# A change to a kernel

A Trainium2 kernel in raw Bass. Each change is traced through the code before it is run; then its result is given, and at the end why.

## The inputs

From the reference program:

~~~python
kernel_name = 'mk_adaln_attn_ffn_d1_seqx_r8_b8c92d'
~~~

The reference program's inputs, by name, type and shape:

~~~text
x: float32 [128, 32, 512]
cond_128: float32 [128, 128]
fside_S_0: float32 [32]
L0_cond_W0: float32 [128, 128]
L0_cond_b0: float32 [128]
L0_cond_W1: float32 [128, 128]
L0_cond_b1: float32 [128]
L0_cond_W2: float32 [128, 8]
L0_cond_b2: float32 [8]
L0_cond_weight: float32 [8, 32, 32, 1]
L0_cond_bias_k: float32 [8, 32]
L0_attn_in_proj_w: float32 [10304, 512]
L0_attn_conv_weight: float32 [6144, 4]
L0_attn_conv_bias: float32 [6144]
L0_attn_dt_bias: float32 [64]
L0_attn_A_log: float32 [64]
L0_attn_D: float32 [64]
L0_attn_norm_weight: float32 [4096]
L0_attn_out_proj_w: float32 [512, 4096]
L0_cond2_weight: float32 [32, 8, 9]
L0_cond2_c_weight: float32 [32, 128]
L0_ffn_qweight: int32 [8, 512, 16]
L0_ffn_lut4: float32 [512, 16]
L0_ffn_lut8: float32 [512, 256]
L0_ffn_bias: float32 [512]
~~~

## The kernel

This version passes the check below. Parts that the changes do not touch are left out, as marked.

~~~python
from contextlib import ExitStack
import concourse.bass as bass
from concourse import mybir
F32 = mybir.dt.float32
F32R = mybir.dt.float32r
I32 = mybir.dt.int32
U8 = mybir.dt.uint8
ALU = mybir.AluOpType
ACT = mybir.ActivationFunctionType
AX = mybir.AxisListType
ds = bass.ds
P = 128
NB, L, DM = 128, 32, 512
TOK = NB * L
BLK = 512
NBLK = TOK // BLK
TT = BLK // P
BT = P // L
KC = DM // P
H, HP, NS, G = 64, 64, 128, 8
INNER = H * HP
GN = G * NS
CONV = INNER + 2 * GN
HG = H // G
GI = INNER // G
CT = GI // P
TAPS = 4
EPS = 1e-5
NEXP = 8
NCODE = 256
OT = DM // P
NIT = G * NBLK
NW4, NW8 = 15, 17
NLOW = 16
KW = 9
R = 4
NQ = (KW - 1 + R - 1) // R + 1
MW = P + NQ - 1
CG = 8
NSQ = 2
NCBQ = KW * R
MASK_T2 = 64.0 * 64.0 * (1.0 + 2.0 ** -23)
DECAY_FLOOR = -200.0
LOGA_CAP = 85.0
PASSES = ((0, 0), (0, 1), (1, 0))
NCV = 2 + CT
NPJ_ALL = NCV + CT
NWC = NCV + CT + KC
SEGB = TT * HG * L // 512
NSTAGE = 4
PREP = 8
NLD, NLD2 = 10, 4
TOP = 163808
WT_BYTES = 4 * NPJ_ALL * 2 * DM
HT_BYTES = 4 * 2 * KC * BLK
# ... lines 56 to 58 left out
CTX_AT = X2_AT + 4 * TT * DM
BIAS_AT = CTX_AT + 4 * TOK
PROJ_BANK = (0, 1, 2, 0, 1, 2, 0, 1, 2, 0)
class Shared:
    pass
def stage1(nc, a, sh):
    with ExitStack() as ctx:
        def sb(name, shape, dt=F32):
            return ctx.enter_context(nc.sbuf_tensor(name, shape, dt))
        def sem(name):
            return ctx.enter_context(nc.semaphore(name))
# ... lines 70 to 111 left out
        p_mlp = ctx.enter_context(nc.psum_tensor("p_mlp", [P, 512], F32))
        p_agg = sh.p_cv
        p_wdt = ctx.enter_context(nc.psum_tensor("p_wdt", [P, 512], F32))
        p_h = [ctx.enter_context(nc.psum_tensor(f"p_h{u}", [P, 512], F32)) for u in range(2)] + p_agg
        p_dt = [ctx.enter_context(nc.psum_tensor(f"p_dt{u}", [P, 512], F32)) for u in range(2)]
# ... lines 117 to 145 left out
        def by_position(plane):
            return plane.rearrange("p t (w s k) -> p t w k s", s=8, k=4)
        with nc.Block() as block:
# ... lines 149 to 157 left out
                def load_x(j, u):
                    sp.dma_start(xb[u][:, :, :], x_blk[ds(j, 1)].rearrange("o p t d -> p (o t) d")).then_inc(s_x[u], 16)
# ... lines 160 to 169 left out
                def store_phases(j, u):
                    sp.wait_ge(s_xp, j + 1)
                    sp.dma_start(acc_v[ds(j, 1)].rearrange("o p t d -> p (o t) d"),
                                 xp[u][:, :, :, :].rearrange("p t r m -> p t (r m)")).then_inc(s_xst[u], 16)
# ... lines 174 to 238 left out
            def _(pe):
                pe.wait_ge(s_ld, 16 * NLD)
                pe.wait_ge(s_const, 2)
                pe.transpose(p_mlp[:, 0:NB], cond[:, :], sh.ident[:, :])
                pe.transpose(p_mlp[:, NB:NB + L], cw[:, :], sh.ident[0:L, 0:L]).then_inc(s_pe, 1)
                pe.wait_ge(s_dve, 2)
                pe.matmul(p_mlp[:, 256:256 + NB], w0[:, :], cond_t[:, :], start=True, stop=True).then_inc(s_pe, 1)
                pe.matmul(p_h[0][:, 0:L], cond_t[:, :], cw_t[:, :], start=True, stop=True).then_inc(s_pe, 1)
                pe.wait_ge(s_act, 1)
                pe.matmul(p_mlp[:, 384:384 + NB], w1[:, :], h1[:, :], start=True, stop=True).then_inc(s_pe, 1)
                pe.wait_ge(s_act, 2)
                pe.matmul(p_mlp[:, 192:192 + NEXP], h2[:, :], w2[:, :], start=True, stop=True).then_inc(s_pe, 1)
                pe.wait_ge(s_dve, 6)
                pe.transpose(p_agg[0][0:NEXP, 0:NB], att[:, :], sh.ident[:, :]).then_inc(s_pe, 1)
                pe.wait_ge(s_dve, 7)
                for u in range(2):
                    pe.matmul(p_agg[u][:, :], att_t[:, :], experts[:, u * 512:(u + 1) * 512], start=True, stop=True)
                pe.matmul(p_mlp[:, 208:208 + L], att_t[:, :], bias_k[:, :], start=True, stop=True).then_inc(s_pe, 1)
                pe.wait_ge(s_ld2, 16 * NLD2)
                for k in range(KC):
# ... lines 259 to 262 left out
                def turn_dt(j, u):
                    pe.wait_ge(s_dtsp, j + 2)
                    pe.wait_ge(s_dt, j + 1)
                    for t in range(TT):
                        ins = pe.transpose(p_dtT[u][:, t * H:(t + 1) * H], dt_t[:, ds(j * BLK + t * P, P)], sh.ident[0:H, 0:H])
                    ins.then_inc(s_dtT, 1)
                def pair_of_blocks(jj, first):
                    def mix_chunk(u, k):
                        j = 2 * jj + u
                        pe.wait_ge(s_lo, KC * j + k + 1)
                        for t in range(TT):
                            pe.matmul(p_h[k][:, t * P:(t + 1) * P], xb[u][:, t, k * P:(k + 1) * P],
                                      mix[:, ds(TT * j + t, 1), :].rearrange("p o n -> p (o n)"),
                                      start=(t == 0), stop=False, skip_group_check=True)
                        pe.matmul(p_h[k][:, :], ones_row[:, :], aggb_row[:, ds(BLK * j, BLK)],
                                  start=False, stop=True, skip_group_check=True).then_inc(s_hp, 1)
                    def dt_block(u):
                        j = 2 * jj + u
                        pe.wait_ge(s_lo, KC * (j + 1) + KC)
                        pe.wait_ge(s_dtpos, j + 1)
                        for n, (l, r) in enumerate(PASSES):
                            for k in range(KC):
                                ins = pe.matmul(p_dt[u][0:H, :], wdt_t[:, l, k, :], ht[u][:, r, k, :],
                                                start=(n == 0 and k == 0), stop=(n == 2 and k == KC - 1))
                        ins.then_inc(s_dtp, 1)
# ... lines 288 to 329 left out
                def softplus_log(j, u):
                    act.wait_ge(s_dtp, j + 1)
                    act.wait_ge(s_dtsp, j + 1)
                    act.activation(sp_e[:, :], p_dt[u][0:H, :], ACT.Abs, bias=dtb[:, :]).then_inc(s_dtabs, 1)
                    act.wait_ge(s_dtabs, j + 1)
                    act.activation(sp_e[:, :], sp_e[:, :], ACT.Exp, scale=-1.0).then_inc(s_dtexp, 1)
                    act.wait_ge(s_dtexp, 2 * j + 1)
                    act.activation(sp_e[:, :], sp_e[:, :], ACT.Ln, bias=1.0).then_inc(s_dtexp, 1)
                def high_pair(jj, first):
                    for u in range(2):
                        act.wait_ge(s_hst[u], 16 * jj + 16)
                        act.wait_ge(s_dtpos, 2 * jj + u + 1)
                        for k in range(KC):
                            act.wait_ge(s_hp, KC * (2 * jj + u) + k + 1)
                            act.activation(ht[u][:, 0, k, :], p_h[k][:, :], ACT.Copy).then_inc(s_hi, 1)
                        if not (first and u == 0):
                            softplus_log(2 * jj + u - 1, 1 - u)
# ... lines 347 to 358 left out
            def _(dve):
                bit_words = bits[:, :, :, :].rearrange("p n t i -> p (n t i)").bitcast(I32)
                WORDS = OT * DM // 4
                def take_bits():
                    v = bit_words.rearrange("p (n t w s) -> p n t w s", n=8, t=OT, s=8)
                    for s in range(8):
                        ins = dve.tensor_scalar(v[:, :, :, :, s], qw[:, :, :, :].rearrange("p t n w -> p n t w"), s,
                                                byte_ones[:, :].bitcast(I32), ALU.logical_shift_right, ALU.bitwise_and)
                    ins.then_inc(s_bits, 1)
# ... lines 368 to 376 left out
                dve.wait_ge(s_dve, 3)
                dve.tensor_reduce(nmax[:, :], logit[:, :], axis=AX.X, op=ALU.max, negate=True).then_inc(s_dve, 1)
                dve.wait_ge(s_act, 3)
                dve.reciprocal(erec[:, :], esum[:, :]).then_inc(s_dve, 1)
                dve.wait_ge(s_dve, 5)
                dve.tensor_scalar(att[:, :], att[:, :], erec[:, :], None, ALU.mult).then_inc(s_dve, 1)
                dve.wait_ge(s_pe, 6)
                dve.tensor_copy(att_t[:, :], p_agg[0][0:NEXP, 0:NB]).then_inc(s_dve, 1)
# ... lines 385 to 406 left out
                dve.tensor_scalar(sh.mask0[:, :, :].rearrange("p t (w k s) -> p t w k s", s=8, k=4), by_position(bits[:, 0, :, :]), -1.0, None,
                                  ALU.mult).then_inc(s_bits, 1)
                def join_high_bits():
                    for b in (5, 6, 7):
# ... lines 411 to 423 left out
                dve.wait_ge(s_neg, 3)
                dve.tensor_scalar(sh.neg_a[:, :], sh.neg_a[:, :], -1.0, None, ALU.mult).then_inc(s_neg, 1)
                dve.wait_ge(s_bits, 3)
                dve.wait_ge(s_lutx, 2)
                dve.wait_ge(s_plane, 3)
                def keep_dt(j):
                    dve.wait_ge(s_dtT, j + 1)
                    dve.tensor_copy(sh.dt[:, TT * j:TT * (j + 1), :].rearrange("p t h -> p (t h)"), p_dtT[j % 2][:, 0:TT * H]).then_inc(s_dt, 1)
                def softplus(j, u):
                    blk = dt_t[:, ds(BLK * j, BLK)]
                    dve.wait_ge(s_dtabs, j + 1)
                    dve.tensor_scalar(blk, p_dt[u][0:H, :], dtb[:, :], 0.0, ALU.add, ALU.max).then_inc(s_dtpos, 1)
                    dve.wait_ge(s_dtexp, 2 * j + 2)
                    dve.wait_ge(s_dtpos, j + 3)
                    dve.tensor_tensor(blk, blk, sp_e[:, :], ALU.add).then_inc(s_dtsp, 1)
                def low_pair(jj):
                    def pair(n, dst, done=0):
                        if NW4 * jj + done:
                            dve.wait_ge(s_w4, NW4 * jj + done)
                        dve.tensor_scalar(dst.bitcast(I32), sh.mask0[:, jj, :], lut4[:, jj, 2 * n + 1:2 * n + 2].bitcast(I32),
                                          lut4[:, jj, 2 * n:2 * n + 1].bitcast(I32), ALU.bitwise_and, ALU.bitwise_xor).then_inc(s_w4, 1)
                    def join(b, dst, src, done):
                        dve.wait_ge(s_w4, NW4 * jj + done)
                        dve.copy_predicated(dst, sh.low_bits[:, b, jj, :], src).then_inc(s_w4, 1)
                    def low_part(u, k):
                        dve.wait_ge(s_hi, KC * (2 * jj + u) + k + 1)
                        dve.tensor_tensor(ht[u][:, 1, k, :], p_h[k][:, :], ht[u][:, 0, k, :].bitcast(F32), ALU.subtract).then_inc(s_lo, 1)
# ... lines 451 to 490 left out
def stage2(nc, a, sh):
    with ExitStack() as ctx:
        def sb(name, shape, dt=F32):
            return ctx.enter_context(nc.sbuf_tensor(name, shape, dt))
        def sem(name):
            return ctx.enter_context(nc.semaphore(name))
# ... lines 497 to 504 left out
        xc = sb("xc", [P, NCV, BLK])
# ... lines 506 to 510 left out
        adts = sb("adts", [P, 2, TT * HG], F32R)
        segr = sb("segr", [P, 2, TT * HG, L], F32R)
        decay = y[:, CT // 2:, :].rearrange("p c n -> p (c n)").rearrange("p (t h l) -> p t h l", t=TT, h=HG)
        cbm = sb("cbm", [P, TT, P])
        dtx = sb("dtx", [P, TT, GI])
        m = nc.alloc_sbuf_tensor_at("m", [P, HG, TT, P], F32, offset=gy_at)
        rv = sb("rv", [P, TT])
        r = sb("r", [P, TT])
        leaf = stage[2:] + [sb(f"leaf8_{n}", [P, DM]) for n in range(2)]
        here = sb("here", [P, DM], U8)
        warm = sb("warm", [P, 1])
        bank = sh.p_cv + [ctx.enter_context(nc.psum_tensor(f"bank{n}", [P, 512], F32)) for n in range(2, 8)]
        XT, SEG, CB, YB, OUT, SSQ, NEXT = (3, 4), (5, 7), 6, (6, 7), (2, 3, 4, 5), 6, (5, 1)
        s_stage = [sem(f"s2_stage{n}") for n in range(NSTAGE)]
        s_wps = sem("s2_wps")
        s_whi = sem("s2_whi")
        s_wlo = sem("s2_wlo")
        s_raw = [sem(f"s2_raw{u}") for u in range(2)]
        s_nps = sem("s2_nps")
        s_nhi = sem("s2_nhi")
        s_nlo = sem("s2_nlo")
        s_nst = sem("s2_nst")
        s_wt = [sem(f"s2_wt{n}") for n in range(NCV + CT)]
        s_wot = sem("s2_wot")
        s_cvp = sem("s2_conv_params")
# ... lines 536 to 539 left out
        s_proj = sem("s2_proj")
        s_tap = sem("s2_tap")
        s_cvstep = sem("s2_cvstep")
        s_conv = sem("s2_conv")
        s_silu = sem("s2_silu")
        s_z = sem("s2_z")
# ... lines 546 to 548 left out
        s_exp = sem("s2_exp")
        s_xt = sem("s2_xt")
        s_dtx = sem("s2_dtx")
        s_cb = sem("s2_cb")
        s_cbm = sem("s2_cbm")
        s_yp = sem("s2_yp")
        s_y = sem("s2_y")
# ... lines 556 to 561 left out
        s_rv = sem("s2_rv")
# ... lines 563 to 567 left out
        NCP, NDP = 6, 3
        NPJ = NCV + CT
        with nc.Block() as block:
# ... lines 571 to 574 left out
            def load_conv_params(g, queue):
                for lo, n, c0 in ((0, 1, INNER + g * NS), (1, 1, INNER + GN + g * NS), (2, CT, g * GI)):
                    queue.dma_start(cvw[:, lo:lo + n, :], cw[ds(c0, n * P), :].rearrange("(c p) k -> p c k", p=P)).then_inc(s_cvp, 16)
                    queue.dma_start(cvb[:, lo:lo + n], cb[ds(c0, n * P), :].rearrange("(c p) o -> p (c o)", p=P)).then_inc(s_cvp, 16)
            def load_d_norm(g, queue):
                for u in range(2):
                    queue.dma_start(dsk[u * HP:(u + 1) * HP, :], d_v[u, ds(g, 1), :].to_broadcast([HP, CT])).then_inc(s_dnp, 16)
                queue.dma_start(nw[:, :], nw_v[ds(g, 1)].rearrange("o p c -> p (o c)")).then_inc(s_dnp, 16)
            @block.sync
            def _(sp):
# ... lines 585 to 587 left out
                def load_h(j):
                    sp.dma_start(ht[:, :, :, :].rearrange("p a k n -> p (a k n)").bitcast(F32), sh.h_d[j]).then_inc(s_ht, 16)
                w_out_v = w_out.rearrange("(m r) i -> r m i", r=R)
                def rows_of(n, g):
                    if n >= NPJ:
                        return w_out_v[n - NPJ, :, ds(g * GI, GI)]
                    first = ([2 * INNER + g * NS, 2 * INNER + GN + g * NS] + [INNER + g * GI + c * P for c in range(CT)]
                             + [g * GI + c * P for c in range(CT)])
                    return w_in[ds(first[n], P), :]
                def next_chunks(j):
                    return 2 + j, (j % 2 if j < NBLK - KC else NPJ + j - (NBLK - KC))
                def load_raw(g, j):
                    for u, n in enumerate(next_chunks(j)):
                        sp.dma_start(stage[u][:, :], rows_of(n, g)).then_inc(s_raw[u], 16)
                def step(g, j, last):
# ... lines 603 to 612 left out
                    if turn:
                        for n in range(NPJ - 1):
# ... lines 615 to 617 left out
                            if n == NCV:
                                sp.wait_ge(s_conv, NCV * (it + 1))
                                load_conv_params(nxt, sp)
                    if over:
# ... lines 622 to 629 left out
                    if not last:
                        sp.wait_ge(s_nlo, 2 * it + 2)
                        for u, n in enumerate(next_chunks(j)):
                            sp.dma_start(sh.wt_d[ds(g, 1), n].rearrange("o p n -> p (o n)"),
# ... lines 634 to 671 left out
            def _(pool):
# ... lines 673 to 682 left out
                for s in range(R):
                    rows = slice(s * L, (s + 1) * L)
                    same = sh.gmask[rows, rows].rearrange("p (g o) -> p g o", o=CG)
                    for q in range(NQ):
                        for r_out in range(R):
                            k = R * q + s - r_out
                            if 0 <= k < KW:
                                pool.tensor_tensor(sh.cbq[rows, q, r_out, :].rearrange("p (g o) -> p g o", o=CG),
                                                   sh.cbn[rows, :, k].unsqueeze(1).to_broadcast([L, L // CG, CG]), same,
                                                   ALU.mult).then_inc(sh.s_cbq, 1)
                pool.wait_ge(sh.s_cbq, NCBQ)
                with pool.Fori(0, NIT) as it:
                    for half in range(2):
                        pool.wait_ge(s_adt, 4 * it + 3 + half)
                        pool.wait_ge(s_seg, SEGB * it + SEGB)
                        pool.tensor_tensor(segr[:, half, :, :], adts[:, half, :].bitcast(F32).unsqueeze(2).to_broadcast([P, TT * HG, L]),
                                           sh.mask_le[:, :].unsqueeze(1).to_broadcast([P, TT * HG, L]), ALU.mult).then_inc(s_segr, 1)
                    pool.wait_ge(s_rv, it + 2)
                    pool.tensor_tensor(r[:, :], rv[:, :], sh.neg_half[:, 0:TT], ALU.pow).then_inc(s_r, 1)
                pool.memset(sh.x2p0[:, :, 0:1], 0.0).then_inc(sh.s_halo, 1)
                pool.memset(sh.x2p0[:, :, 1 + P:], 0.0).then_inc(sh.s_halo, 1)
            @block.tensor
            def _(pe):
# ... lines 706 to 715 left out
                def attend(g, j, prepare):
                    it = NBLK * g + j
                    def project(n):
                        pe.wait_ge(s_wt[n], 16 * g + 16)
                        pb = bank[PROJ_BANK[n]]
                        for q, (l, rr) in enumerate(PASSES):
                            for k in range(KC):
                                ins = pe.matmul(pb[:, :], wt[:, n, l, k, :], ht[:, rr, k, :],
                                                start=(q == 0 and k == 0), stop=(q == 2 and k == KC - 1))
                        ins.then_inc(s_proj, 1)
                    def turn_x(t):
                        for c in range(CT):
                            ins = pe.transpose(bank[XT[t % 2]][:, c * P:(c + 1) * P], xc[:, 2 + c, t * P:(t + 1) * P], sh.ident[:, :])
                        ins.then_inc(s_xt, 1)
                    def scan(c):
                        for t in range(TT):
                            if c == 0:
                                pe.wait_ge(s_dtx, TT * it + t + 1)
                            for u in range(2):
                                h = 2 * c + u
                                ins = pe.matmul(bank[YB[c % 2]][u * HP:(u + 1) * HP, t * P:(t + 1) * P], dtx[:, t, h * HP:(h + 1) * HP],
                                                m[:, h, t, :], start=True, stop=True)
                        ins.then_inc(s_yp, 1)
                    pe.wait_ge(s_ht, 16 * it + 16)
                    for n in range(NCV):
                        if n == 0:
                            pe.wait_ge(s_z, CT * it + CT)
                        elif n == 2:
                            pe.wait_ge(s_acc, TT * it + 1)
                        elif n >= 3:
                            pe.wait_ge(s_conv, NCV * it + n - 2)
                        project(n)
                    pe.wait_ge(s_segr, 2 * it + 4)
                    pe.wait_ge(s_acc, TT * it + TT)
                    pe.wait_ge(s_y, CT * it + CT)
                    for q in range(SEGB):
                        for half in range(2):
                            ins = pe.matmul(bank[SEG[q]][:, :], sh.mask_gtr[:, :],
                                            segr[:, half, q * 2 * HG:(q + 1) * 2 * HG, :].rearrange("p h l -> p (h l)"),
                                            start=(half == 0), stop=(half == 1))
                        ins.then_inc(s_seg, 1)
                    pe.wait_ge(s_conv, NCV * it + 4)
                    project(NCV)
                    pe.wait_ge(s_silu, NCV * it + 2)
                    pe.wait_ge(s_rv, it + 1)
                    for t in range(TT):
                        ins = pe.matmul(bank[CB][:, t * P:(t + 1) * P], xc[:, 0, t * P:(t + 1) * P], xc[:, 1, t * P:(t + 1) * P],
                                        start=True, stop=True)
                    ins.then_inc(s_cb, 1)
                    for c in (1, 2):
                        pe.wait_ge(s_conv, NCV * it + 4 + c)
                        project(NCV + c)
                        for t in (2 * c - 2, 2 * c - 1):
                            if c == 1:
                                pe.wait_ge(s_silu, NCV * it + NCV)
                            else:
                                pe.wait_ge(s_dtx, TT * it + t - 1)
                            turn_x(t)
                    for u in range(2 if prepare else 0):
                        pe.wait_ge(s_raw[u], 16 * it + 16)
                        if u == 0:
                            pe.wait_ge(s_exp, SEGB * it + 1)
                        else:
                            pe.wait_ge(s_z, CT * it + CT + 2)
                        for k in range(KC):
                            ins = pe.transpose(bank[NEXT[u]][:, k * P:(k + 1) * P], stage[u][:, k * P:(k + 1) * P], sh.ident[:, :])
                        ins.then_inc(s_nps, 1)
                    pe.wait_ge(s_cbm, it + 1)
                    scan(0)
                    pe.wait_ge(s_exp, SEGB * it + SEGB)
                    scan(1)
                    pe.wait_ge(s_z, CT * it + CT + 1)
                    project(NCV + 3)
                    for c in (2, 3):
                        pe.wait_ge(s_y, CT * it + CT + c - 1)
                        scan(c)
                    pe.wait_ge(s_z, CT * it + CT + 3)
                    if prepare:
                        pe.wait_ge(s_nlo, 2 * it + 2)
                    pe.wait_ge(s_dtx, TT * it + TT)
                    pe.wait_ge(s_wot, 16 * KC * g + 16 * KC)
                    for c in range(CT):
                        if c == CT - 1:
                            pe.wait_ge(s_y, CT * it + CT + 3)
                            pe.wait_ge(s_sqsum, (CT - 1) * (it + 1))
                            for t in range(TT):
# ... lines 802 to 814 left out
                with pe.Fori(0, NBLK) as j:
                    attend(G - 1, j, False)
                pe.wait_ge(s_z, CT * NIT + CT)
                pe.wait_ge(sh.s_cbq, NCBQ)
                pe.wait_ge(sh.s_halo, 2)
                pe.wait_ge(sh.s_x2p[0][0], 16 * R)
                for t in range(2):
                    conv2(pe, bank[t], sh.x2p0, sh.cbq, t).then_inc(sh.s_cv, 1)
            @block.scalar
            def _(act):
# ... lines 825 to 827 left out
                for n in range(NWC):
                    act.wait_ge(s_wps, n + 1)
                    if n < NPJ:
                        act.activation(wt[:, n, 0, :, :].rearrange("p k c -> p (k c)"), bank[n % PREP][:, :], ACT.Copy).then_inc(s_whi, 1)
                    else:
                        k = n - NPJ
                        act.activation(wot[:, 0, :, k * P:(k + 1) * P], bank[n % PREP][:, :].rearrange("p (c d) -> p c d", c=CT),
                                       ACT.Copy).then_inc(s_whi, 1)
                def attend(g, j, prepare):
                    it = NBLK * g + j
                    def silu(n):
                        act.wait_ge(s_conv, NCV * it + n + 1)
                        act.activation(xc[:, n, :], xc[:, n, :], ACT.Silu).then_inc(s_silu, 1)
                    def gate(c):
                        act.wait_ge(s_proj, NPJ * it + NCV + c + 1)
                        act.activation(z[:, c, :], bank[PROJ_BANK[NCV + c]][:, :], ACT.Silu).then_inc(s_z, 1)
                    def high(c):
                        act.wait_ge(s_u, CT * it + c + 1)
                        act.activation(gy[:, c, 0, :], z[:, c, :], ACT.Copy).then_inc(s_uhi, 1)
                        act.activation(y[:, c, :], y[:, c, :], ACT.Square).then_inc(s_sq, 1)
# ... lines 848 to 856 left out
                    for q in range(SEGB):
                        act.wait_ge(s_seg, SEGB * it + SEGB + q + 1)
                        act.activation(decay[:, 2 * q:2 * q + 2, :, :].rearrange("p t h l -> p (t h l)"),
                                       bank[SEG[q]][:, :], ACT.Exp).then_inc(s_exp, 1)
                    silu(NCV - 2)
                    silu(NCV - 1)
# ... lines 863 to 865 left out
                    for u in range(2 if prepare else 0):
                        act.wait_ge(s_nps, 2 * it + u + 1)
                        act.wait_ge(s_nst, 32 * it + 32)
                        act.activation(wnext[:, u, 0, :], bank[NEXT[u]][:, :], ACT.Copy).then_inc(s_nhi, 1)
                    high(0)
                    high(1)
# ... lines 872 to 880 left out
            def _(dve):
# ... lines 882 to 896 left out
                def attend(wt_tile, gl, j, prepare):
                    g = G // OT * wt_tile + gl
                    it = NBLK * g + j
                    def w8_step(done):
                        dve.wait_ge(s_w8, NW8 * it + done + 1)
                    def pair(n, dst, done):
                        w8_step(done)
                        dve.tensor_scalar(dst.bitcast(I32), sh.mask0[:, wt_tile, :], lut8[:, ds(NLOW * it + 2 * n + 1, 1)],
                                          lut8[:, ds(NLOW * it + 2 * n, 1)], ALU.bitwise_and, ALU.bitwise_xor).then_inc(s_w8, 1)
                    def join(b, dst, src, done=None):
                        if done is not None:
                            w8_step(done)
                            dve.sem_inc(s_w8go, 1)
                        dve.copy_predicated(dst, sh.low_bits[:, b, wt_tile, :], src).then_inc(s_w8, 1)
                    def find_here(done):
                        w8_step(done)
                        dve.tensor_scalar(here[:, :], sh.hi[:, wt_tile, :], sh.code_no[:, ds(NBLK * gl + j, 1)], None,
                                          ALU.is_equal).then_inc(s_w8, 1)
                    dve.wait_ge(s_segr, 2 * it + 2)
                    dve.tensor_tensor(adt[:, :, :], sh.dt[:, ds(TT * j, TT), ds(HG * g, HG)],
                                      sh.neg_a[:, ds(HG * g, HG)].unsqueeze(1).to_broadcast([P, TT, HG]), ALU.mult).then_inc(s_adt, 1)
                    dve.wait_ge(s_adt, 4 * it + 1)
                    dve.tensor_scalar(adt[:, :, :], adt[:, :, :], DECAY_FLOOR, None, ALU.max).then_inc(s_adt, 1)
                    dve.wait_ge(s_adt, 4 * it + 2)
                    adt_v = adt[:, :, :].rearrange("p t h -> p (t h)")
                    dve.tensor_copy(adts[:, 0, :], adt_v).then_inc(s_adt, 1)
                    dve.wait_ge(s_adt, 4 * it + 3)
                    dve.tensor_tensor(adts[:, 1, :], adt_v, adts[:, 0, :].bitcast(F32), ALU.subtract).then_inc(s_adt, 1)
                    for n in range(NCV):
                        dve.wait_ge(s_tap, NCV * it + n + 1)
                        for k in range(1, TAPS):
                            src = bank[PROJ_BANK[n]][:, :].rearrange("p (b l) -> p b l", l=L)[:, :, 0:L - k]
                            dst = xc[:, n, :].rearrange("p (b l) -> p b l", l=L)[:, :, k:L]
                            ins = dve.scalar_tensor_tensor(dst, src, cvw[:, n, TAPS - 1 - k:TAPS - k], dst, ALU.mult, ALU.add)
                            if k < TAPS - 1:
                                ins.then_inc(s_cvstep, 1)
                                dve.wait_ge(s_cvstep, (TAPS - 2) * (NCV * it + n) + k)
                        ins.then_inc(s_conv, 1)
                        if n == 2:
                            pair(0, la, 0)
                        elif n == 3:
                            pair(1, lb, 0)
                        elif n == 4:
                            pair(2, lc, 0)
                        elif n == 5:
                            pair(3, ld, 0)
                            find_here(0)
                    dve.wait_ge(s_cb, it + 1)
                    dve.tensor_tensor(cbm[:, :, :], bank[CB][:, :].rearrange("p (t n) -> p t n", t=TT),
                                      sh.mask_cb[:, :].unsqueeze(1).to_broadcast([P, TT, P]), ALU.mult).then_inc(s_cbm, 1)
                    def scan_matrix(t):
                        dve.wait_ge(s_exp, SEGB * it + t // 2 + 1)
                        dve.tensor_tensor(m[:, :, t, :].rearrange("p h (c l) -> p h c l", l=L),
                                          cbm[:, t, :].rearrange("p (c l) -> p c l", l=L).unsqueeze(1).to_broadcast([P, HG, BT, L]),
                                          decay[:, t, :, :].unsqueeze(2).to_broadcast([P, HG, BT, L]), ALU.mult)
                    def times_dt(t):
                        dve.wait_ge(s_xt, TT * it + t + 1)
                        dve.tensor_tensor(dtx[:, t, :].rearrange("p (h c) -> p h c", h=HG),
                                          bank[XT[t % 2]][:, :].rearrange("p (h c) -> p h c", h=HG),
                                          sh.dt[:, ds(TT * j + t, 1), ds(HG * g, HG)].rearrange("p o h -> p (o h)").unsqueeze(2).to_broadcast([P, HG, HP]),
                                          ALU.mult).then_inc(s_dtx, 1)
                    dve.wait_ge(s_cbm, it + 1)
                    scan_matrix(0)
                    scan_matrix(1)
                    times_dt(0)
                    times_dt(1)
                    scan_matrix(2)
                    scan_matrix(3)
                    times_dt(2)
                    times_dt(3)
                    for u in range(2 if prepare else 0):
                        dve.wait_ge(s_nhi, 2 * it + u + 1)
                        dve.tensor_tensor(wnext[:, u, 1, :], bank[NEXT[u]][:, :], wnext[:, u, 0, :].bitcast(F32),
                                          ALU.subtract).then_inc(s_nlo, 1)
                    def low(c):
                        dve.wait_ge(s_uhi, CT * it + c + 1)
                        dve.tensor_tensor(gy[:, c, 1, :], z[:, c, :], gy[:, c, 0, :].bitcast(F32), ALU.subtract).then_inc(s_ulo, 1)
                    for c in range(CT):
                        dve.wait_ge(s_yp, CT * it + c + 1)
                        if c == 0:
                            dve.wait_ge(s_dnp, 16 * NDP * g + 16 * NDP)
                        dve.scalar_tensor_tensor(y[:, c, :], xc[:, 2 + c, :], dsk[:, c:c + 1], bank[YB[c % 2]][:, :],
                                                 ALU.mult, ALU.add).then_inc(s_y, 1)
                        dve.wait_ge(s_z, CT * it + CT + c + 1)
                        dve.wait_ge(s_y, CT * it + CT + c + 1)
                        dve.scalar_tensor_tensor(z[:, c, :], z[:, c, :], nw[:, c:c + 1], y[:, c, :], ALU.mult, ALU.mult).then_inc(s_u, 1)
                        if c > 0:
                            low(c - 1)
                    def add_squares(c, done):
                        dve.wait_ge(s_sq, CT * it + c + 1)
                        if c > 1:
                            dve.wait_ge(s_sqsum, (CT - 1) * it + c - 1)
                        w8_step(done)
                        dve.tensor_tensor(y[:, 0, :], y[:, 0, :], y[:, c, :], ALU.add).then_inc(s_sqsum, 1)
# ... lines 991 to 1004 left out
                    dve.tensor_scalar(rv[:, :], bank[SSQ][:, 0:TT * NSQ].rearrange("p (t n) -> p t n", t=TT)[:, :, 0], 1.0 / GI, EPS,
                                      ALU.mult, ALU.add).then_inc(s_rv, 1)
                    join(1, lc, ld)
                    join(2, lb, lc, 14)
# ... lines 1009 to 1014 left out
                    for t in range(TT):
                        dve.wait_ge(s_out, TT * it + t + 1)
                        dve.scalar_tensor_tensor(acc[:, t, :], bank[OUT[t]][:, :], r[:, t:t + 1], acc[:, t, :],
                                                 ALU.mult, ALU.add).then_inc(s_acc, 1)
                for wt_tile in range(OT):
                    with dve.Fori(0, G // OT - (wt_tile == OT - 1)) as gl:
# ... lines 1021 to 1024 left out
def conv2(pe, out, phases, cbq, t):
    for b in range(BT):
        for q in range(NQ):
            ins = pe.matmul(out[:, b * P:(b + 1) * P], phases[:, BT * t + b, q:q + P], cbq[:, q, :, :].rearrange("p r o -> p (r o)"),
                            start=(q == 0), stop=(q == NQ - 1))
    return ins
def stage3(nc, a, sh, out):
    with ExitStack() as ctx:
        def sb(name, shape, dt=F32):
            return ctx.enter_context(nc.sbuf_tensor(name, shape, dt))
        def sem(name):
            return ctx.enter_context(nc.semaphore(name))
# ... lines 1037 to 1049 left out
        p_ss = [ctx.enter_context(nc.psum_tensor(f"p_ss{u}", [P, 512], F32)) for u in range(2)]
        p_y = [[ctx.enter_context(nc.psum_tensor(f"p_y{u}{q}", [P, 512], F32)) for q in range(2)] for u in range(2)]
        p_tr = p_y[1] + p_ss + p_y[1] + [p_ss[1], p_y[0][1]]
        READ_OUT = (0, 0, 0, 0, 1, 2, 4, 0)
# ... lines 1054 to 1065 left out
        s_y = sem("s3_y")
# ... lines 1067 to 1069 left out
        NJJ = NBLK // 2
        TILES = [(u, t) for u in range(2) for t in range(TT)]
        def two_on(jj, u, t):
            if t + 2 < TT:
                return jj, u, t + 2
            return (jj, 1, t + 2 - TT) if u == 0 else (jj + 1, 0, t + 2 - TT)
        def no(jj, u, t):
            return TT * (2 * jj + u) + t
        with nc.Block() as block:
# ... lines 1079 to 1083 left out
                def load_rows(jj, u):
                    sp.dma_start(x2[u][:, :, :, :].rearrange("p t r m -> p t (r m)"),
                                 x2_v[ds(2 * jj + u, 1)].rearrange("o p t d -> p (o t) d")).then_inc(s_x2[u], 16)
                def load_phases(jj, u, halves=(0, 1)):
                    for h in halves:
                        bs = slice(h * BLK // L // 2, (h + 1) * BLK // L // 2)
                        for s in range(R):
                            sp.dma_start(x2p[u][s * L:(s + 1) * L, bs, 1:1 + P],
                                         x2p_v[ds(2 * jj + u, 1), s, :, bs, :].rearrange("o i b m -> i (o b) m")).then_inc(s_x2p[u][h], 16)
                def store(jj, u, t):
                    sp.wait_ge(s_fin, no(jj, u, t) + 1 + TT)
                    sp.dma_start(out_v[ds(2 * jj + u, 1), t].rearrange("o p d -> p (o d)"), res[u][:, t, :]).then_inc(s_out[u], 16)
# ... lines 1096 to 1118 left out
                def low(jj, u, t):
                    pool.wait_ge(s_x3hi, no(jj, u, t) + 1)
                    pool.tensor_tensor(x3t[:, 1, t, :, :].rearrange("p r n -> p (r n)"), x3[t % 2][:, :, :].rearrange("p r n -> p (r n)"),
                                       x3t[:, 0, t, :, :].rearrange("p r n -> p (r n)").bitcast(F32), ALU.subtract).then_inc(s_x3lo, 1)
                def with_bias(jj, u, t):
                    if t == 0:
                        pool.wait_ge(s_x2[u], 16 * jj + 16)
                    pool.wait_ge(s_fin, no(jj, u, t) + 1)
                    pool.tensor_tensor(xb[:, t, :].rearrange("p (m r) -> p m r", r=R), x2[u][:, t, :, :].rearrange("p r m -> p m r"),
                                       bias[:, :].rearrange("p (m r) -> p m r", r=R), ALU.add).then_inc(s_xb, 1)
# ... lines 1129 to 1140 left out
            def _(pe):
# ... lines 1142 to 1153 left out
                def conv(jj, u, t):
                    if t % 2 == 0:
                        pe.wait_ge(s_x2p[u][t // 2], 16 * R * jj + 16 * R)
                    pe.wait_ge(s_x3, no(jj, u, t) + 1)
                    conv2(pe, p_cv[t % 2], x2p[u], cbq, t).then_inc(s_cv, 1)
                def squares(jj, u, t):
                    pe.wait_ge(s_sqs, no(jj, u, t) + 3)
                    pe.wait_ge(s_hot, 2 * no(jj, u, t) + 2)
                    pe.matmul(p_ss[t % 2][:, 0:NSQ], sqs[t % 2][:, :], sh.ones[:, 0:NSQ], start=True, stop=True).then_inc(s_ss, 1)
                def ffn(jj, u, t):
                    pe.wait_ge(s_x3lo, no(jj, u, t) + 3)
                    pe.wait_ge(s_fin, no(jj, u, t) + 3)
                    for q in range(2):
                        pe.wait_ge(s_wlo, R * q + R)
                        for n, (l, rr) in enumerate(PASSES):
                            for r in range(R):
                                ins = pe.matmul(p_y[t % 2][q][:, :], x3t[:, l, t, r, :], wq[:, q, rr, r, :],
                                                start=(n == 0 and r == 0), stop=(n == 2 and r == R - 1))
                    ins.then_inc(s_y, 1)
                pe.wait_ge(s_halo, 4)
                with pe.Fori(0, NJJ - 1) as jj:
# ... lines 1175 to 1184 left out
            def _(act):
                def weights_high(q):
                    for r in range(R):
                        act.wait_ge(s_wps, R * q + r + 1)
                        act.activation(wq[:, q, 0, r, :], p_tr[R * q + r][:, :], ACT.Copy).then_inc(s_whi, 1)
                def tile(j, t):
                    act.wait_ge(s_x3, TT * j + t + 3)
                    act.wait_ge(s_y, TT * j + t + 1)
                    act.activation(x3t[:, 0, t, :, :], x3[t % 2][:, :, :], ACT.Copy).then_inc(s_x3hi, 1)
                    act.wait_ge(s_sqs, TT * j + t + 1)
                    act.activation(sq[t % 2][:, :, :], x3[t % 2][:, :, :], ACT.Square).then_inc(s_sq, 1)
# ... lines 1196 to 1205 left out
            def _(dve):
# ... lines 1207 to 1211 left out
                def weights_low(q):
                    for r in range(R):
                        dve.wait_ge(s_whi, R * q + r + 1)
                        dve.tensor_tensor(wq[:, q, 1, r, :], p_tr[R * q + r][:, :], wq[:, q, 0, r, :].bitcast(F32), ALU.subtract).then_inc(s_wlo, 1)
                dve.wait_ge(s_par, 32)
                def context(jj, u, t):
                    dve.wait_ge(s_cv, no(jj, u, t) + 1)
                    dve.wait_ge(s_x3lo, no(jj, u, t) + 1)
                    dve.tensor_tensor(x3[t % 2][:, :, :].rearrange("p r (b o) -> p r b o", o=L),
                                      p_cv[t % 2][:, :].rearrange("p (b r o) -> p r b o", r=R, o=L),
                                      ctxb[:, ds(no(jj, u, t) * P, P)].rearrange("p (b o) -> p b o", o=L).unsqueeze(1).to_broadcast([P, R, BT, L]),
                                      ALU.add).then_inc(s_x3, 1)
                def norm(jj, u, t):
                    dve.wait_ge(s_sq, no(jj, u, t) + 1)
                    dve.wait_ge(s_hot, 2 * no(jj, u, t) + 2)
                    dve.tensor_reduce(sqs[t % 2][:, :], sq[t % 2][:, :, :].rearrange("p r n -> p n r"), axis=AX.X, op=ALU.add).then_inc(s_sqs, 1)
                def choose(jj, u, t):
                    dve.wait_ge(s_ss, no(jj, u, t) + 1)
                    dve.wait_ge(s_fin, no(jj, u, t) + 1)
                    dve.tensor_scalar(hot[:, t:t + 1], p_ss[t % 2][:, 0:1], MASK_T2, None, ALU.is_gt).then_inc(s_hot, 1)
                    dve.tensor_scalar(cold[:, t:t + 1], p_ss[t % 2][:, 0:1], MASK_T2, None, ALU.is_le).then_inc(s_hot, 1)
                def finish(jj, u, t):
                    dve.wait_ge(s_y, no(jj, u, t) + 1 + TT)
                    dve.wait_ge(s_xb, no(jj, u, t) + 1)
                    dve.wait_ge(s_hot, 2 * no(jj, u, t) + 6)
                    if t == 0:
                        dve.wait_ge(s_out[u], 16 * TT * jj + 16 * TT)
                    dve.scalar_tensor_tensor(res[u][:, t, :], p_y[t % 2][1][:, :], hot[:, t:t + 1], xb[:, t, :],
                                             ALU.mult, ALU.add).then_inc(s_half, 1)
                    dve.wait_ge(s_half, no(jj, u, t) + 1)
                    dve.scalar_tensor_tensor(res[u][:, t, :], p_y[t % 2][0][:, :], cold[:, t:t + 1], res[u][:, t, :],
                                             ALU.mult, ALU.add).then_inc(s_fin, 1)
                context(0, 0, 0)
                weights_low(0)
# ... lines 1246 to 1261 left out
def build(nc, a, out):
    sh = Shared()
    with ExitStack() as ctx:
        def sb(name, shape, dt=F32):
            return ctx.enter_context(nc.sbuf_tensor(name, shape, dt))
        ctx.enter_context(nc.allow_non_contiguous_dma(reason="parameters laid out by channel, a few KB"))
        sh.ident = sb("ident", [P, P])
        sh.ones = sb("ones", [P, P])
        sh.w8 = sb("w8", [P, OT, DM])
        sh.cbn = sb("cbn", [P, CG, KW])
        sh.cbq = sb("cbq", [P, NQ, R, L])
        sh.gmask = sb("gmask", [P, P])
        def sem(name):
            return ctx.enter_context(nc.semaphore(name))
        sh.s_accst = sem("residual_stored")
        sh.s_cbn = sem("conv2_weights_loaded")
        sh.s_mask = sem("conv2_mask")
        sh.s_cbq = sem("conv2_weights_spread")
        sh.s_halo = sem("halo_zeroed")
        sh.s_w = sem("w4_loaded")
        sh.s_par = sem("ctx_bias_loaded")
        sh.s_x2 = [sem(f"rows_loaded{u}") for u in range(2)]
        sh.s_x2p = [[sem(f"phases_loaded{u}{h}") for h in range(2)] for u in range(2)]
        sh.s_cv = sem("conv2_done")
        sh.p_cv = [ctx.enter_context(nc.psum_tensor(f"p_cv{u}", [P, 512], F32)) for u in range(2)]
        def at_top(name, shape, offset, dt=F32):
            return nc.alloc_sbuf_tensor_at(name, shape, dt, offset=TOP + offset)
        sh.wt = at_top("wt", [P, NCV + CT, 2, KC, P], 0, F32R)
        sh.ht = at_top("ht", [P, 2, KC, BLK], WT_BYTES, F32R)
        sh.acc = at_top("acc", [P, TT, DM], WT_BYTES + HT_BYTES)
        sh.w4_nat = at_top("w4_nat", [P, OT, DM], W4_AT)
        sh.x2p0 = at_top("x2p0", [P, BLK // L, MW], X2P_AT)
        sh.x2_0 = at_top("x2_0", [P, TT, R, P], X2_AT)
        sh.ctx_all = at_top("ctx_all", [P, TOK], CTX_AT)
        sh.bias = at_top("bias", [P, DM], BIAS_AT)
        attn = ctx.enter_context(ExitStack())
        def sb2(name, shape, dt=F32):
            return attn.enter_context(nc.sbuf_tensor(name, shape, dt))
        sh.mask_cb = sb2("mask_cb", [P, P])
        sh.mask_gt = sb2("mask_gt", [P, P])
        sh.mask_gtr = sb2("mask_gtr", [P, P], F32R)
        sh.mask_le = sb2("mask_le", [P, L])
        sh.neg_half = sb2("neg_half", [P, TT])
        sh.code_no = sb2("code_no", [P, NLOW])
        sh.dt = sb2("dt_all", [P, TOK // P, H])
        sh.neg_a = sb2("neg_a", [P, H])
        sh.mask0 = sb2("mask0", [P, OT, DM], I32)
        sh.low_bits = sb2("low_bits", [P, 4, OT, DM], U8)
        sh.hi = sb2("hi_code", [P, OT, DM], U8)
        sh.lut8 = sb2("lut8", [P, OT, NCODE])
        sh.h_d = nc.dram_tensor("h_d", (NBLK, P, 2 * KC * BLK), F32).ap()
        sh.acc_d = nc.dram_tensor("acc_d", (TOK, DM), F32).ap()
        sh.agg_d = nc.dram_tensor("agg_d", (NB, L, L), F32).ap()
        sh.aggb_d = nc.dram_tensor("aggb_d", (2, NB, L), F32).ap()
        sh.ctxb_d = nc.dram_tensor("ctxb_d", (NB, L), F32).ap()
        sh.wt_d = nc.dram_tensor("wt_d", (G, NWC, P, 2 * KC * P), F32).ap()
        sh.w4_d = nc.dram_tensor("w4_d", (P, OT * DM), F32).ap()
# ... lines 1319 to 1322 left out
_INS = ["x", "cond_128", "fside_S_0", "L0_cond_W0", "L0_cond_b0", "L0_cond_W1", "L0_cond_b1", "L0_cond_W2", "L0_cond_b2",
# ... lines 1324 to 1326 left out
def kernel(**inputs):
# ... lines 1328 to 1332 left out
    for name in _INS:
        v = np.ascontiguousarray(inputs[name])
        arrays[f"in_{name}"] = v
        aps[name] = nc.dram_tensor(f"in_{name}", v.shape, mybir.dt.from_np(v.dtype), kind="ExternalInput").ap()
    out = nc.dram_tensor("out_0", (NB, L, DM), F32, kind="ExternalOutput").ap()
# ... lines 1338 to 1341 left out
~~~

## The check

Each version is built for the chip and then run in the instruction-level simulator with its race detector on. The run must end, and the outputs must be finite and agree with the reference within bounds. A version can fail by a data race, a semaphore race, a deadlock, NaN or inf, wrong values, a read of memory that it has not written, or a refusal by the build. The simulator fills memory that was never written with NaN and refuses most reads of bytes that still belong to an earlier tile.

## Change 1, to the kernel above

~~~diff
--- before.py
+++ after.py
@@ -520,7 +520,7 @@
         here = sb("here", [P, DM], U8)
         warm = sb("warm", [P, 1])
         bank = sh.p_cv + [ctx.enter_context(nc.psum_tensor(f"bank{n}", [P, 512], F32)) for n in range(2, 8)]
-        XT, SEG, CB, YB, OUT, SSQ, NEXT = (3, 4), (5, 7), 6, (6, 7), (2, 3, 4, 5), 6, (5, 1)
+        XT, SEG, CB, YB, OUT, SSQ, NEXT = (3, 4, 5, 7), (5, 7), 6, (6, 7), (2, 3, 4, 5), 6, (0, 1)
         s_stage = [sem(f"s2_stage{n}") for n in range(NSTAGE)]
         s_wps = sem("s2_wps")
         s_whi = sem("s2_whi")
@@ -725,7 +725,7 @@
                         ins.then_inc(s_proj, 1)
                     def turn_x(t):
                         for c in range(CT):
-                            ins = pe.transpose(bank[XT[t % 2]][:, c * P:(c + 1) * P], xc[:, 2 + c, t * P:(t + 1) * P], sh.ident[:, :])
+                            ins = pe.transpose(bank[XT[t]][:, c * P:(c + 1) * P], xc[:, 2 + c, t * P:(t + 1) * P], sh.ident[:, :])
                         ins.then_inc(s_xt, 1)
                     def scan(c):
                         for t in range(TT):
@@ -745,38 +745,31 @@
                         elif n >= 3:
                             pe.wait_ge(s_conv, NCV * it + n - 2)
                         project(n)
+                    pe.wait_ge(s_silu, NCV * it + 2)
+                    pe.wait_ge(s_rv, it + 1)
+                    pe.wait_ge(s_y, CT * it + CT)
+                    for t in range(TT):
+                        ins = pe.matmul(bank[CB][:, t * P:(t + 1) * P], xc[:, 0, t * P:(t + 1) * P], xc[:, 1, t * P:(t + 1) * P],
+                                        start=True, stop=True)
+                    ins.then_inc(s_cb, 1)
                     pe.wait_ge(s_segr, 2 * it + 4)
                     pe.wait_ge(s_acc, TT * it + TT)
-                    pe.wait_ge(s_y, CT * it + CT)
                     for q in range(SEGB):
                         for half in range(2):
                             ins = pe.matmul(bank[SEG[q]][:, :], sh.mask_gtr[:, :],
                                             segr[:, half, q * 2 * HG:(q + 1) * 2 * HG, :].rearrange("p h l -> p (h l)"),
                                             start=(half == 0), stop=(half == 1))
                         ins.then_inc(s_seg, 1)
-                    pe.wait_ge(s_conv, NCV * it + 4)
-                    project(NCV)
-                    pe.wait_ge(s_silu, NCV * it + 2)
-                    pe.wait_ge(s_rv, it + 1)
-                    for t in range(TT):
-                        ins = pe.matmul(bank[CB][:, t * P:(t + 1) * P], xc[:, 0, t * P:(t + 1) * P], xc[:, 1, t * P:(t + 1) * P],
-                                        start=True, stop=True)
-                    ins.then_inc(s_cb, 1)
-                    for c in (1, 2):
+                    for c in range(CT - 1):
                         pe.wait_ge(s_conv, NCV * it + 4 + c)
                         project(NCV + c)
-                        for t in (2 * c - 2, 2 * c - 1):
-                            if c == 1:
-                                pe.wait_ge(s_silu, NCV * it + NCV)
-                            else:
-                                pe.wait_ge(s_dtx, TT * it + t - 1)
-                            turn_x(t)
+                    pe.wait_ge(s_silu, NCV * it + NCV)
+                    pe.wait_ge(s_exp, SEGB * it + SEGB)
+                    for t in range(TT):
+                        turn_x(t)
                     for u in range(2 if prepare else 0):
                         pe.wait_ge(s_raw[u], 16 * it + 16)
-                        if u == 0:
-                            pe.wait_ge(s_exp, SEGB * it + 1)
-                        else:
-                            pe.wait_ge(s_z, CT * it + CT + 2)
+                        pe.wait_ge(s_z, CT * it + CT + 1 + u)
                         for k in range(KC):
                             ins = pe.transpose(bank[NEXT[u]][:, k * P:(k + 1) * P], stage[u][:, k * P:(k + 1) * P], sh.ident[:, :])
                         ins.then_inc(s_nps, 1)
@@ -784,7 +777,8 @@
                     scan(0)
                     pe.wait_ge(s_exp, SEGB * it + SEGB)
                     scan(1)
-                    pe.wait_ge(s_z, CT * it + CT + 1)
+                    if prepare:
+                        pe.wait_ge(s_nlo, 2 * it + 1)
                     project(NCV + 3)
                     for c in (2, 3):
                         pe.wait_ge(s_y, CT * it + CT + c - 1)
@@ -922,7 +916,13 @@
                     dve.tensor_copy(adts[:, 0, :], adt_v).then_inc(s_adt, 1)
                     dve.wait_ge(s_adt, 4 * it + 3)
                     dve.tensor_tensor(adts[:, 1, :], adt_v, adts[:, 0, :].bitcast(F32), ALU.subtract).then_inc(s_adt, 1)
+                    def spread_cb():
+                        dve.wait_ge(s_cb, it + 1)
+                        dve.tensor_tensor(cbm[:, :, :], bank[CB][:, :].rearrange("p (t n) -> p t n", t=TT),
+                                          sh.mask_cb[:, :].unsqueeze(1).to_broadcast([P, TT, P]), ALU.mult).then_inc(s_cbm, 1)
                     for n in range(NCV):
+                        if n == NCV - 1:
+                            spread_cb()
                         dve.wait_ge(s_tap, NCV * it + n + 1)
                         for k in range(1, TAPS):
                             src = bank[PROJ_BANK[n]][:, :].rearrange("p (b l) -> p b l", l=L)[:, :, 0:L - k]
@@ -941,9 +941,6 @@
                         elif n == 5:
                             pair(3, ld, 0)
                             find_here(0)
-                    dve.wait_ge(s_cb, it + 1)
-                    dve.tensor_tensor(cbm[:, :, :], bank[CB][:, :].rearrange("p (t n) -> p t n", t=TT),
-                                      sh.mask_cb[:, :].unsqueeze(1).to_broadcast([P, TT, P]), ALU.mult).then_inc(s_cbm, 1)
                     def scan_matrix(t):
                         dve.wait_ge(s_exp, SEGB * it + t // 2 + 1)
                         dve.tensor_tensor(m[:, :, t, :].rearrange("p h (c l) -> p h c l", l=L),
@@ -952,18 +949,14 @@
                     def times_dt(t):
                         dve.wait_ge(s_xt, TT * it + t + 1)
                         dve.tensor_tensor(dtx[:, t, :].rearrange("p (h c) -> p h c", h=HG),
-                                          bank[XT[t % 2]][:, :].rearrange("p (h c) -> p h c", h=HG),
+                                          bank[XT[t]][:, :].rearrange("p (h c) -> p h c", h=HG),
                                           sh.dt[:, ds(TT * j + t, 1), ds(HG * g, HG)].rearrange("p o h -> p (o h)").unsqueeze(2).to_broadcast([P, HG, HP]),
                                           ALU.mult).then_inc(s_dtx, 1)
                     dve.wait_ge(s_cbm, it + 1)
-                    scan_matrix(0)
-                    scan_matrix(1)
-                    times_dt(0)
-                    times_dt(1)
-                    scan_matrix(2)
-                    scan_matrix(3)
-                    times_dt(2)
-                    times_dt(3)
+                    for t in range(TT):
+                        scan_matrix(t)
+                    for t in range(TT):
+                        times_dt(t)
                     for u in range(2 if prepare else 0):
                         dve.wait_ge(s_nhi, 2 * it + u + 1)
                         dve.tensor_tensor(wnext[:, u, 1, :], bank[NEXT[u]][:, :], wnext[:, u, 0, :].bitcast(F32),
~~~

### Trace

1. The hunks in order.
 - Constants: `XT` goes from (3, 4) to (3, 4, 5, 7), and `NEXT` from (5, 1) to (0, 1).
 - `turn_x`: the bank is `XT[t]`, not `XT[t % 2]`.
 - PE `attend`: CB (bank 6) moves before SEG (banks 5, 7). The three gate projections run together, then all four `turn_x`. `NEXT` waits only on `s_raw` and `s_z`.
 - PE before `project(NCV + 3)`: `pe.wait_ge(s_z, CT * it + CT + 1)` goes. `s_nlo >= 2 * it + 1` comes, under `if prepare`.
 - DVE: `spread_cb` runs before convolution 5, and the old block is removed.
 - DVE: `times_dt` reads `XT[t]`; all `scan_matrix` calls come before all `times_dt` calls.

2. Could `spread_cb` deadlock? DVE waits for `s_cb >= it + 1` after convolutions 0 to 4. PE issues projections 0 to 5 first; projection 5 needs `s_conv >= 6*it + 3`, which DVE has already supplied. CB then needs `s_silu >= 6*it + 2`, meaning convolutions 0 and 1. ACT's lines 848-856 are left out, but `silu(NCV - 2)` and `silu(NCV - 1)` are printed after the exps, so the first four are consistent with coming before them. The other two CB waits, `s_rv >= it + 1` and `s_y >= 4*it + 4`, are previous-iteration values. No cycle appears in the printed lines.

3. Is bank 6 free for the earlier CB? Its previous users are `YB[0]` and SSQ. `s_y >= CT * it + CT` now stands before CB, and `s_rv >= it + 1` covers the DVE read of SSQ. `s_y` begins at CT, as DVE's own `s_y >= CT*it + CT + c + 1` following increment c shows. Later, scan(0) writes bank 6 after `pe.wait_ge(s_cbm, it + 1)`. Those waits close bank 6.

4. SEG writes banks 5 and 7. Bank 5 was `OUT[3]`, closed by `pe.wait_ge(s_acc, TT * it + TT)`. Bank 7 was `YB[1]`, closed by the `s_y` wait, still earlier on the in-order PE. The new X users of these banks in the previous iteration were read by `times_dt` before scan(0) finished waiting on `s_dtx`.

5. Do X transposes hit a live SEG bank? At it = 0, `s_exp >= 2` is reached only after both exps, so banks 5 and 7 have been read; at it = 100 the value is 202, and at it = NIT - 1 it is 2*NIT. Banks 3 and 4 were `OUT[1]` and `OUT[2]`, covered by `s_acc`. The chunks of `xc` are ready by `s_silu >= 6*it + 6`.

 Then bank 7 is rewritten by scan(1). scan(0) has waited for `s_dtx` up to `4*it + 4`, so `times_dt(3)` has read it. Bank 5 is rewritten by OUT after that as well.

6. Does scan read an unwritten `m`? `m` has no increment of its own, but all four `scan_matrix` instructions precede every `times_dt` on DVE, whose queue the Trainium skill calls strict FIFO. `s_dtx >= 4*it + 1` therefore follows all of them. `decay` shares `y` chunks 2 and 3, and DVE writes those chunks only after the matrices. That aliasing stays ordered.

7. Gate banks: `PROJ_BANK[6:10]` is 0, 1, 2, 0. Projections 6, 7 and 8 wait for `s_conv` 6*it + 4, 5 and 6, which free banks 0, 1 and 2 from chunks 3, 4 and 5.

8. With `prepare` true, NEXT[0] overwrites bank 0 after `s_z >= 4*it + 5`, so gate(0) has read it. NEXT[1] overwrites bank 1 after `s_z >= 4*it + 6`. ACT copies bank 0, raising `s_nhi`; DVE subtracts from it, raising `s_nlo` to 2*it + 1. Projection 9 waits for exactly that value before writing bank 0. At it = 0 the value is 1. NEXT[1] is released before the next iteration by the later `s_nlo >= 2 * it + 2`.

9. Could the new `s_nlo` wait form a cycle? DVE's subtraction needs the ACT copy, and the copy needs NEXT, issued earlier on PE. If gate(3) stood before the ACT copies there would be a cycle, because gate(3) needs projection 9. Lines 863-865 are left out and settle it; the three slots fit gates 0 to 2. No cycle can be asserted from printed lines.

10. With `prepare` false, which wait protects bank 0? `with pe.Fori(0, NBLK) as j: attend(G - 1, j, False)` runs g = 7. The NEXT loop is `range(0)`, so its `s_z` waits vanish, and the `s_nlo` wait is skipped too. Projection 6 writes bank 0; ACT's `gate(0)` reads it through `bank[PROJ_BANK[NCV + c]]` and raises `s_z` to 4*it + 5. Projection 9 then writes bank 0 with `start=True`.

11. Can another wait carry gate(0)'s completion to PE? After projection 6, PE waits are:
 - `s_conv`: raised by DVE after taps, with no gate involved.
 - `s_silu >= 6*it + 6`: raised by ACT after silu(5). The unseen lines right after that call are where the early gates fit, so this does not supply gate(0).
 - `s_exp`: raised before the last two silus on ACT.
 - `s_cbm`: raised by DVE before convolution 5.
 - `s_dtx`: raised after `times_dt`, which waits on `s_xt`; the matrices before it wait on `s_exp`. Neither comes from a gate.

 `pe.wait_ge(s_z, CT * it + CT + 3)` stands after projection 9 and scans 2 and 3. `s_y >= CT*it + CT + 1` also follows projection 9. So nothing printed orders the read before the overwrite.

12. At the first trip of that last group, it = 7*NBLK, and the removed wait would have required `s_z >= 4*it + 5`; only `s_z >= 4*it + 4`, from projection 0, is known. The middle and last trips have the same gap. The Trainium skill's PSUM page says that a TensorE write and a ScalarE read of one bank and quadrant at once is a collision the chip does not arbitrate. Even if gate(0) usually finishes in time, no semaphore orders the pair.

13. Weighing: the reordered CB, the X banks and the prepared NEXT path close. The possible cycle over gate(3) rests on unseen lines. The fault carried by printed lines is bank 0 in the unprepared last group: gate(0) on ACT against projection 9 on PE. Unless hidden ACT lines place gate(0) before the last silu, the detector should report a data race there. The forecast is B.

Verdict before the run: it fails with a data race (chance of passing: 13 in 100).

### Result

The version failed with a data race.

~~~text
PsumBankConflict: PSUM bank conflict (core 0): PE WRITE(p_cv0) and the earlier Activation READ(p_cv0) both use PSUM bank 0, partitions 0-31, and nothing orders them: the earlier instruction is Activation instruction #1737 and engine PE is only synchronized with Activation instructions through #1736.
Prior Instruction I-2739 : ACT Activation wait:S[s2_proj]>=R[Activation_tmp_2736] out=[dt.float32@z_set:[[2048, 128], [1, 512]]] in=[dt.float32@p_cv0_set:[[512, 128], [1, 512]], 0, 1, 0] func=ActivationFunctionType.Silu  update:S[s2_z]++1
Current Instruction I-2358 :  PE Matmult wait:S[s2_wt9]>=128 out=[dt.float32@p_cv0_set:[[512, 128], [1, 512]]] in=[dt.float32r@ht_50_set:[[4096, 128], [1, 512]], dt.float32r@wt_49_set+9216:[[10240, 128], [1, 128]]] start_tensor_calc=True stop_tensor_calc=False tile_size=(128, 128) tile_position=(0, 0) 
~~~

## Trying a fix

Step 10 found it. Current I-2358 is PE's `project(NCV + 3)`: `s2_wt9>=128` is 16 * 7 + 16, so g = 7, unprepared. Prior I-2739 is ACT's `gate(0)`, Activation #1737, reading `p_cv0`; PE knows only #1736. The dropped `s_z` wait must stand there whatever `prepare` is.

~~~diff
--- before.py
+++ after.py
@@ -780,4 +780,5 @@
                     if prepare:
                         pe.wait_ge(s_nlo, 2 * it + 1)
+                    pe.wait_ge(s_z, CT * it + CT + 1)
                     project(NCV + 3)
                     for c in (2, 3):
~~~

The count CT * it + CT + 1 is reached only after `gate(0)` has read bank 0, so projection 9 follows that read in every group. With `prepare` true, the NEXT[0] transposes already wait for this count. With it false, `gate(0)` needs only projection 6, issued earlier on PE, so no cycle appears. Left-out ACT lines, or a second fault in the last group's later lines, remain the small risk. Chance of passing: 93 in 100.

The patched version passed the check.

The pass confirms the missing order, and the restored wait cures the fault; the patched version was not run on a chip. The patch puts back this one wait, keeps the rest of the change and adds no order in prepared groups, so "must stand there whatever `prepare` is" is false: an `else` beside the `s_nlo` wait would do. "`gate(0)` needs only projection 6" is also false: ACT runs in order, so whatever stands before `gate(0)`, in left-out lines, must come first.

## Why change 1 failed

The rule that decides is the one the message states: two engines used one PSUM bank and nothing ordered them. Before the change, the unconditional `pe.wait_ge(s_z, CT * it + CT + 1)` ordered them in every group. The Trainium skill's PSUM page says that such a meeting in one bank and quadrant raises an error and corrupts reads. The code settles no overlap in time, so harm on a chip is possible, not certain.

The trace in hindsight. The forecast of the trace was right. Step 10 decided it, by following the path with `prepare` false. Step 11 then listed PE's remaining waits, but left out the `s_wt[n]` waits inside `project`; the report, whose write itself carries such a wait, shows that they do not order the pair.

One number is false, in step 5: "at it = 100 the value is 202". `NIT` is 8 \* 8 = 64, so the last trip is it = 63, where `SEGB * it + SEGB` is 128; no trip 100 exists. The step's conclusion stands.

Steps 2, 9 and 11 rested on left-out ACT lines. The report settles step 11's doubt, since PE was not yet synchronised with the read. That the patched version passes settles that steps 2 and 9 hide no deadlock in the simulator.

To carry over. When an unconditional semaphore wait is replaced by one under a flag, trace the flag's false path and check that some wait, directly or through other engines, still orders the last reader of each reused PSUM bank before the next write.
